# A change to a kernel

A Trainium2 kernel in raw Bass. Each change is traced through the code before it is run; then its result is given, and at the end why.

## The inputs

From the reference program:

~~~python
kernel_name = 'mk_gnn_resnorm_d4_gnn_r64_590b6a'
~~~

The reference program's inputs, by name, type and shape:

~~~text
x: float32 [50000, 256]
src: int32 [25000]
dst: int32 [25000]
edge_type_16: int32 [25000]
edge_type_24: int32 [25000]
edge_weight: float32 [25000]
L0_gnn_W: float32 [256, 512]
L0_gnn_gamma: float32 [256]
L0_gnn_beta: float32 [256]
L1_gnn_W1: float32 [16, 64, 4, 4]
L1_gnn_root1: float32 [256, 256]
L1_gnn_bias1: float32 [256]
L1_gnn_W2: float32 [16, 64, 4, 4]
L1_gnn_root2: float32 [256, 256]
L1_gnn_bias2: float32 [256]
L2_gnn_relation_emb: float32 [24, 256]
L2_gnn_fc_w: float32 [256, 512]
L2_gnn_fc_b: float32 [256]
L3_gnn_W1: float32 [256, 256]
L3_gnn_b1: float32 [256]
L3_gnn_W2: float32 [256, 256]
L3_gnn_b2: float32 [256]
~~~

## The kernel

This version passes the check below. Parts that the changes do not touch are left out, as marked.

~~~python
from contextlib import ExitStack
import numpy as np
import concourse.bass as bass
from concourse import mybir
F32 = mybir.dt.float32
BF16 = mybir.dt.bfloat16
F16 = mybir.dt.float16
I32 = mybir.dt.int32
ALU = mybir.AluOpType
ACT = mybir.ActivationFunctionType
AX = mybir.AxisListType
P = 128
N_NODES, D, N_EDGES = 50000, 256, 25000
TILES = -(-N_NODES // P)
ROWS = TILES * P
RING = 8
# ... lines 17 to 23 stand in the diff
R1, R2 = 16, 24
ROW = D + 2 * R2
# ... lines 26 to 38 stand in the diff
class Graph:
    def __init__(self, sb, name, shares):
        self.meta = sb(f"{name}_meta", [P, ITEMS, FIELDS], F32)
        self.keep = sb(f"{name}_keep", [P, ITEMS], F32)
        if shares:
            self.first = sb(f"{name}_first", [P, ITEMS], F32)
            self.share = sb(f"{name}_share", [P, ITEMS], F32)
        self.table = sb(f"{name}_table", [1, 4, ITEMS], I32)
        self.octet_row = sb(f"{name}_octet_row", [1, ITEMS // OCT], I32)
        self.groups = sb(f"{name}_groups", [1, 1], I32)
    def prepare(self, sb, name):
        self.buckets = {k: sb(f"{name}_{k}", [P, TILES + 1], I32 if k.startswith("int") else F32)
                        for k in ("count", "end", "base", "seed", "int", "int2")}
class Relations:
    def __init__(self, sb):
        self.place = sb("rel_place", [EP, EC], I32)
        self.source = sb("rel_source", [EP, EC], I32)
        self.index = sb("rel_index", [P, CHUNKS], I32)
        self.kind = sb("rel_kind", [1, CHUNKS], I32)
# ... lines 58 to 64 stand in the diff
    def __enter__(self):
        self.ctx.__enter__()
        return self
    def sem(self, name):
        s = self.ctx.enter_context(self.nc.semaphore(f"{self.name}_{name}"))
# ... lines 70 to 73 left out
    def sb(self, name, shape, dt):
        return self.ctx.enter_context(self.nc.sbuf_tensor(f"{self.name}_{name}", shape, dt))
# ... lines 76 to 86 left out
class Landing:
    def __init__(self, sb, name, size=CHUNK_SLOTS * D):
# ... lines 89 to 93 left out
def load_groups(eng, graph):
    return eng.value_load(graph.groups[0:1, 0:1], min_val=-(-TILES // RING), max_val=-(-MAX_ITEMS // RING))
def move_tiles(sp, graph, s, tiles, source, result, target, later=(), lead=0):
# ... lines 97 to 99 left out
    def rows_of(n, field, first_item):
        sp.load(regs[n], graph.table[0:1, field, bass.ds(first_item, RING)])
        return [sp.snap(r, min_val=0, max_val=ALL_ROWS - P) for r in regs[n]]
    def load(stream, row, slot, used=None):
        buffer, origin, loaded, done, _ = stream
# ... lines 105 to 139 left out
def gather_rows(pool, graph, s, index, gathered, source, extra=0, field=OTHER, count=N_NODES, between=None, wide=False, clear=False):
# ... lines 141 to 180 left out
def ring_sems(ph, x_done, g_done="g_done", residual=False):
# ... lines 182 to 193 left out
    def step(self, instruction):
        self.count += 1
        instruction.then_inc(self.sem, 1)
        self.eng.wait_ge(self.sem, self.count)
class Scatter:
    LISTS = 20
    def __init__(self, pool, sems, target, place, source):
        self.pool, self.sems, self.target, self.place, self.source, self.sent = pool, sems, target, place, source, 0
    def send(self, column):
        part = self.sent // self.LISTS
        if part >= 2 and self.sent % self.LISTS == 0:
            self.pool.wait_ge(self.sems[part % 2], part // 2 * self.LISTS * 16)
        self.pool.indirect_dma_start(self.target, bass.IndirectOffsetOnAxis(ap=self.place[:, column:column + 1], axis=0),
                                     self.source(column), None).then_inc(self.sems[part % 2], 16)
        self.sent += 1
    def finish(self):
        for k in range(2):
            sent = sum(n // self.LISTS % 2 == k for n in range(self.sent))
            if sent:
                self.pool.wait_ge(self.sems[k], sent * 16)
# ... lines 214 to 216 left out
        self.iota = sb("iota", [P, TILES + 1], F32)
# ... lines 218 to 220 left out
        self.ones_row = sb("ones_row", [P, TILES + 1], F32)
        self.zero_row = sb("zero_row", [P, TILES + 1], BF16)
        self.ones = sb("ones", [P, P], F32)
        self.ones_b = sb("ones_b", [P, P], BF16)
# ... lines 225 to 227 left out
        self.before = sb("before", [P, P], BF16)
# ... lines 229 to 231 left out
        made, numbered, spared = ph.sem("made"), ph.sem("numbered"), ph.sem("spared")
# ... lines 233 to 260 left out
class Tables:
# ... lines 262 to 270 left out
    def make(self, dve, c, graphs, chain):
        KEEP = self.KEEP
        for o in range(2):
            b = graphs[o].buckets
            n = TILES
            for q in range(ITEM_CHUNKS):
# ... lines 277 to 279 left out
                for what, out in (("base", self.base), ("end", self.end)):
                    chain.step(dve.scalar_tensor_tensor(self.junk[:, 0:n], c.iota[:, 0:n], self.tile_id[:, o, q:q + 1],
                                                        b[what][:, 0:n], ALU.is_equal, ALU.mult,
# ... lines 283 to 286 left out
            chain.step(dve.tensor_scalar(v[:, LOAD, :], self.tile_id[:, o, :], float(TILES - 1), float(P), ALU.min, ALU.mult))
            chain.step(dve.tensor_scalar(v[:, LAST, :], self.end[:], -1.0, 0.0, ALU.add, ALU.max))
            chain.step(dve.tensor_tensor(self.tmp[:], self.end[:], c.item_id[:], ALU.subtract))
            chain.step(dve.tensor_scalar(self.tmp[:], self.tmp[:], 1.0, None, ALU.is_equal))
# ... lines 291 to 294 left out
            chain.step(dve.tensor_scalar(self.gi[:, o:o + 1], b["end"][:, n - 1:n], float(RING - 1), None, ALU.add))
            chain.step(dve.tensor_single_scalar(graphs[o].groups[0:1, 0:1], self.gi[0:1, o:o + 1], RING.bit_length() - 1,
                                                op=ALU.logical_shift_right))
    def turn(self, nc, sp, graphs, item_rows, s_rows, s_table):
# ... lines 299 to 305 left out
        for o in range(2):
            g = graphs[o]
# ... lines 308 to 311 left out
    def number(self, dve, graphs, chain):
        for g in graphs:
            rows = g.table[:, LOAD, :].rearrange("a (o k) -> a o k", k=OCT)
            chain.step(dve.tensor_scalar(g.octet_row[:], rows[:, :, 0], float((TILES - OCT) * P), None, ALU.min))
            chain.step(dve.tensor_tensor(self.rows_on[:], rows, g.octet_row[:].unsqueeze(2).broadcast_to([1, ITEMS // OCT, OCT]),
# ... lines 317 to 339 stand in the diff
        passed_chunks = ph.sb("passed_chunks", [1, CHUNKS, R1], F32)
        chunk_kind = ph.sb("chunk_kind", [1, CHUNKS], F32)
        bucket_i = ph.sb("bucket_i", [EP, 2, EC], I32)
        local_i = ph.sb("local_i", [EP, 2, EC], I32)
        keys = ph.sb("keys", [EP, 2, WIDTH + EC], F32)
        values = going_on[:].rearrange("p r c -> p (r c)")[:, 0:2 * (WIDTH + EC)].rearrange("p (o c) -> p o c", o=2)
        junk = seen[:].rearrange("p r c -> p (r c)")[:, 0:JUNKS * (WIDTH + EC)].rearrange("p (o c) -> p o c", o=JUNKS)
# ... lines 347 to 355 stand in the diff
        s_in, s_dve, s_keys = ph.sem("in"), ph.sem("dve"), ph.sem("keys")
        s_per_row, s_before_row = ph.sem("per_row"), ph.sem("before_row")
        s_hot, s_hist, s_start = ph.sem("hot"), ph.sem("hist"), ph.sem("start")
        s_counts, s_total, s_offset, s_values = (ph.sem(n) for n in ("counts", "total", "offset", "values"))
        s_rank, s_empty = ph.sem("rank"), ph.sem("empty")
        s_int, s_split, s_placed = ph.sem("int"), ph.sem("split"), ph.sem("placed")
        s_rec, s_pads, s_nobody, s_weights = (ph.sem(n) for n in ("rec", "pads", "nobody", "weights"))
        s_tab, s_rows, s_table = ph.sem("tab"), ph.sem("rows"), ph.sem("table")
        s_out, s_rel = ([ph.pool_dma_sem(f"{n}{k}") for k in range(2)] for n in ("out", "rel"))
        tables = Tables(ph, spread)
        def flat(t):
            return t[:].rearrange("p o c -> p (o c)")
        with nc.Block() as block:
            @block.sync
            def _(sp):
                for k, column in enumerate((src, dst, kind16, kind24)):
                    sp.dma_start(raw[:, k, :], column.rearrange("(p c) -> p c", p=EP)).then_inc(s_in, 16)
# ... lines 373 to 379 stand in the diff
                loads = load_weights(nc, sp, s_weights, w, parts, a)
                sp.wait_ge(s_tab, 1)
                tables.turn(nc, sp, graphs, item_rows, s_rows, s_table)
                sp.wait_ge(s_pads, 48)
                sp.wait_ge(s_weights, loads * 16)
            @block.vector
            def _(dve):
                chain = Chain(dve, s_dve)
                dve.tensor_copy(keys[:, :, 0:WIDTH], c.iota[0:EP, :].unsqueeze(1).broadcast_to([EP, 2, WIDTH]))
                dve.wait_ge(s_in, 80)
                for o in range(2):
                    chain.step(dve.tensor_single_scalar(bucket_i[:, o, :], raw[:, o, :], 7, op=ALU.logical_shift_right))
                    dve.tensor_copy(keys[:, o, WIDTH:], bucket_i[:, o, :]).then_inc(s_keys, 1)
                    chain.step(dve.tensor_single_scalar(local_i[:, o, :], raw[:, o, :], P - 1, op=ALU.bitwise_and))
                    dve.tensor_copy(rec[o][:, :, OTHER].bitcast(I32), raw[:, 1 - o, :])
                    dve.tensor_copy(rec[o][:, :, NODE], local_i[:, o, :])
                dve.tensor_copy(rec[1][:, :, KIND], raw[:, 2, :])
                dve.tensor_copy(rec[0][:, :, KIND], raw[:, 3, :])
                dve.memset(rec[0][:, :, MESSAGE], 0.0)
                for o in range(2):
                    chain.step(dve.tensor_copy(rec[o][:, :, WEIGHT], wt[:]))
# ... lines 401 to 422 stand in the diff
                chain.step(dve.tensor_copy(message_i[:], message[:]))
                dve.tensor_copy(rec[1][:, :, MESSAGE].bitcast(I32), message_i[:])
                dve.tensor_single_scalar(message_chunk[:], message_i[:], 7, op=ALU.logical_shift_right)
                chain.step(dve.tensor_single_scalar(message_lane[:], message_i[:], P - 1, op=ALU.bitwise_and))
                dve.scalar_tensor_tensor(relations.place[:], message_lane[:], float(CHUNKS), message_chunk[:],
                                         ALU.mult, ALU.add)
# ... lines 429 to 439 stand in the diff
                    for o in range(2):
                        n = column * 2 + o
                        if n >= JUNKS:
                            dve.wait_ge(s_rank, n + 1 - JUNKS)
                        width = WIDTH + column
# ... lines 445 to 469 stand in the diff
                    b = graphs[o].buckets
                    dve.wait_ge(s_total, o + 1)
                    chain.step(dve.tensor_scalar(b["int"][:], total[o][:], float(P - 1), None, ALU.add))
                    chain.step(dve.tensor_single_scalar(b["int2"][:], b["int"][:], 7, op=ALU.logical_shift_right))
                    chain.step(dve.tensor_scalar(b["count"][:], b["int2"][:], 1.0, None, ALU.max))
                    chain.step(dve.tensor_tensor_scan(b["end"][:], c.ones_row[:], b["count"][:], 0.0, ALU.mult, ALU.add))
                    chain.step(dve.tensor_tensor(b["base"][:], b["end"][:], b["count"][:], ALU.subtract))
                    dve.tensor_scalar(b["seed"][:], b["base"][:], float(P), None, ALU.mult).then_inc(s_start, 1)
                for o in range(2):
                    dve.wait_ge(s_offset, o + 1)
                    dve.tensor_copy(values[:, o, 0:WIDTH], hist[o][0:EP, :]).then_inc(s_values, 1)
# ... lines 481 to 496 stand in the diff
                dve.wait_ge(s_table, 32)
                tables.number(dve, graphs, chain)
# ... lines 499 to 515 stand in the diff
                    pe.wait_ge(s_counts, o + 1)
                    pe.matmul(total[o][:], c.ones_b[0:EP, :], row_counts[:, o, :], start=True, stop=True).then_inc(s_total, 1)
                for o in range(2):
                    pe.matmul(hist[o][0:EP, :], c.before[0:EP, 0:EP], row_counts[:, o, :], start=True, stop=False)
                    pe.wait_ge(s_start, o + 1)
                    pe.matmul(hist[o][0:EP, :], c.ones[0:1, 0:EP], graphs[o].buckets["seed"][0:1, :], start=False, stop=True)\
                        .then_inc(s_offset, 1)
            @block.gpsimd
            def _(pool):
                for g in graphs:
                    pool.memset(g.meta[:, :, NODE:WEIGHT], -1.0)
                    pool.memset(g.meta[:, :, WEIGHT], 0.0).then_inc(s_empty, 1)
                    pool.memset(g.meta[:, :, MESSAGE].bitcast(I32), FAR)
                    pool.memset(g.meta[:, :, OTHER].bitcast(I32), FAR).then_inc(s_empty, 1)
# ... lines 530 to 543 stand in the diff
    eng.wait_ge(sem, value)
    eng.sem_inc(s["passed"], 1)
def one_hot(dve, c, graph, out, item, weight, sem):
    dve.tensor_scalar(out, c.iota[:, 0:P], graph.meta[:, bass.ds(item, 1), NODE],
                      weight, ALU.is_equal, ALU.mult).then_inc(sem, 1)
class Pair:
    def __init__(self, group, n):
# ... lines 551 to 554 left out
        self.both = slice(self.slot, self.slot + 2)
# ... lines 556 to 568 left out
def keep_busy(pe, c, spare, n):
    for _ in range(n):
        pe.matmul(spare, c.ones_b[:], c.zero_row[:], start=True, stop=True)
def run_pairs(eng, graph, steps):
    groups = load_groups(eng, graph)
    for n in range(-max(ahead for _, ahead in steps), 0):
        for step, ahead in steps:
            if n + ahead >= 0:
                step(Pair(0, n + ahead))
    with eng.Fori(0, groups) as g:
# ... lines 579 to 584 left out
        for step, ahead in steps:
# ... lines 586 to 591 left out
class Norm:
    def __init__(self, ph, name, eps, slots=RING):
# ... lines 594 to 610 left out
    def spread(self, act, pair, values):
# ... lines 612 to 622 left out
    def apply(self, act, s, pair, result, values, scale=None, done=None):
        pass_wait(act, s, self.shifted, pair.number + 1)
        for _, k in pair.each():
# ... lines 626 to 629 left out
def mean_layer(nc, c, graph, w, gamma, beta, eps, x_in, x_both, x_out, relations, edges, records, rel_source, landing):
    PAIRS_FIXED = TILES // RING * PAIRS
    with Phase(nc, "l0") as ph:
# ... lines 633 to 637 left out
        index = ph.sb("index", [P, RING, 1], I32)
# ... lines 639 to 645 left out
        s_records, s_sources = ([ph.pool_dma_sem(f"{n}{k}") for k in range(2)] for n in ("records", "sources"))
        inner, outer = Norm(ph, "inner", eps), Norm(ph, "outer", eps)
        with nc.Block() as block:
            @block.sync
            def _(sp):
                store_regs, load_regs = ([sp.alloc_register(f"l0_{n}_{k}") for k in range(RING)] for n in ("store", "load"))
                def rows_of(regs, field, first_item):
                    sp.load(regs, graph.table[0:1, field, bass.ds(first_item, RING)])
                    return [sp.snap(r, min_val=0, max_val=ALL_ROWS - P) for r in regs]
# ... lines 655 to 663 left out
                with sp.Fori(0, hops) as g:
# ... lines 665 to 674 left out
                    sp.wait_ge(s["stored"][slot], (hops * 2 + 1) * 16)
                    sp.sem_inc(s["passed"], 1)
                for slot in range(HOP):
                    sp.wait_ge(in_both[slot], (hops + 1) * 16)
# ... lines 679 to 685 stand in the diff
                    for n in range(pair * SCATTERS_LATER // PAIRS_FIXED, (pair + 1) * SCATTERS_LATER // PAIRS_FIXED):
                        if n < EC:
                            by_dst.send(n)
                        elif SOURCES_BEFORE + n - EC < EC:
                            sources.send(SOURCES_BEFORE + n - EC)
                gather_rows(pool, graph, s, index, gathered, x_in, extra=2, between=between, wide=True, clear=True)
                by_dst.finish()
                sources.finish()
                assert by_dst.sent == EC and sources.sent == EC - SOURCES_BEFORE
            @block.vector
            def _(dve):
                def make(pair):
                    for j, k in pair.each():
                        one_hot(dve, c, graph, hot[:, k, :], j, graph.meta[:, bass.ds(j, 1), WEIGHT], s["made"])
                def accumulate(pair):
                    for j, k in pair.each():
# ... lines 702 to 706 left out
                        one_hot(dve, c, graph, hot[:, (k + 2) % RING, :], j + 2, graph.meta[:, bass.ds(j + 2, 1), WEIGHT],
# ... lines 708 to 730 left out
                dve.memset(landing.slots(CHUNK_SLOTS)[:, RING:, :], 0.0).then_inc(s["rest_cleared"], 1)
# ... lines 732 to 769 left out
def count_edges_and_message(nc, c, graphs, all_node_rows, relations, records, rel_source, name, blocks, x_in, messages, landing):
    HALF = RING // 2
# ... lines 772 to 774 left out
    PAIRS_ALL = CHUNKS // 2
    graph, node_rows = graphs[1], all_node_rows[1]
    assert LOOKED <= PAIRS_ALL
    with Phase(nc, name) as ph:
        R = CHUNK_RING
        wide = ph.sb("wide", [P, 2, R1, P], F32)
        gathered, message = landing.slots(CHUNK_SLOTS), ph.sb("message", [P, R, D], F32)
# ... lines 782 to 784 left out
        total = ph.sb("total", [P, R1, ITEMS], F32)
# ... lines 786 to 795 left out
        s = {k: ph.sem(k) for k in ("made", "counted", "taken", "zeroed", "passed", "name_turned", "named", "named_out",
                                    "summed", "hot_t", "kind2", "looked", "own", "shared", "chain", "last", "meta", "indexed",
# ... lines 798 to 800 left out
        s_g = [ph.pool_dma_sem(f"g{k}") for k in range(CHUNK_SLOTS // 2)]
        with nc.Block() as block:
            @block.sync
            def _(sp):
# ... lines 805 to 808 left out
                    sp.dma_start(rows[:, 2 * pair:2 * pair + 2, :], message[:, 2 * n:2 * n + 2, :]).then_inc(s_stored[n], 16)
                def load_names(g):
                    if g >= 2:
                        sp.wait_ge(s["hot_t"], g - 1)
# ... lines 813 to 819 stand in the diff
                    sp.dma_start(all_node_rows[1 - o].rearrange("(q p) n -> p q n", p=P),
                                 names[:, o * ITEM_CHUNKS:(o + 1) * ITEM_CHUNKS, :]).then_inc(s["named_out"], 16)
                sp.wait_ge(s["named_out"], 32)
                for g in range(2):
# ... lines 824 to 829 left out
                with sp.Fori(COUNTED // 2, (groups + 1) // 2) as both:
                    for h in range(2):
                        first = sp.snap((both + 1) * 2 * RING + h * RING, min_val=0, max_val=ITEMS - RING)
# ... lines 833 to 838 left out
                for n in range(R // 2):
                    sp.wait_ge(s_stored[n], CHUNKS // R * 16)
                sp.wait_ge(s["wide"], 16)
            @block.gpsimd
            def _(pool):
# ... lines 844 to 846 left out
                for chunk in range(CHUNKS):
                    slot = chunk % CHUNK_SLOTS
                    if chunk >= CHUNK_SLOTS:
                        pool.wait_ge(s["turned"], (chunk - CHUNK_SLOTS) // 2 + 1)
# ... lines 851 to 854 left out
            def _(dve):
                def kinds(out, item, n):
                    return dve.tensor_tensor(out, graph.meta[:, bass.ds(item, n), KIND].unsqueeze(2).broadcast_to([P, n, R1]),
                                             c.iota[:, 0:R1].unsqueeze(1).broadcast_to([P, n, R1]), ALU.is_equal)
                def make(item, half):
                    quad = slice(half * HALF, (half + 1) * HALF)
                    dve.tensor_tensor(hot[:, quad, :], graph.meta[:, bass.ds(item, HALF), NODE].unsqueeze(2).broadcast_to([P, HALF, P]),
                                      c.iota[:, 0:P].unsqueeze(1).broadcast_to([P, HALF, P]), ALU.is_equal)
                    kinds(kind[:, quad, :], item, HALF).then_inc(s["made"], 1)
# ... lines 864 to 869 left out
                def look(j, h, lap):
                    dve.wait_ge(row_in[h], (lap + 1) * 16)
                    dve.sem_inc(s["passed"], 1)
                    dve.tensor_scalar(hot_t[:, h], row[:, h], c.item_id[:, 0:1], None, ALU.is_equal).then_inc(s["hot_t"], 1)
# ... lines 874 to 888 left out
                dve.wait_ge(s["meta"], 16)
# ... lines 890 to 921 left out
                dve.tensor_scalar(graph.share[:], graph.share[:], 1.0, None, ALU.max).then_inc(s["chain"], 1)
# ... lines 923 to 951 left out
            def _(pe):
                regs = [pe.alloc_register(f"kind_{name}_{k}") for k in range(R)]
                last_regs = [pe.alloc_register(f"last{k}") for k in range(RING)]
                def turn(pair):
                    n = pair % (CHUNK_SLOTS // 2)
                    pe.wait_ge(s_g[n], (pair // (CHUNK_SLOTS // 2) + 1) * 32)
# ... lines 958 to 991 left out
                pe.wait_ge(s["meta"], 16)
# ... lines 993 to 1021 left out
def message_phase(nc, c, relations, name, blocks, x_in, messages, landing):
    with Phase(nc, name) as ph:
        R = CHUNK_RING
# ... lines 1025 to 1030 left out
        s_wide, s_turned, s_xt, s_product, s_message, s_out = (
# ... lines 1032 to 1034 left out
        s_g = [ph.pool_dma_sem(f"g{k}") for k in range(CHUNK_SLOTS // 2)]
        laps = CHUNKS // R
        with nc.Block() as block:
# ... lines 1038 to 1051 left out
            def _(pool):
                limit = pool.alloc_register(f"limit_{name}")
                pool.reg_mov(limit, N_NODES - 1)
                for chunk in range(CHUNKS):
                    slot = chunk % CHUNK_SLOTS
                    if chunk >= CHUNK_SLOTS:
                        pool.wait_ge(s_turned, (chunk - CHUNK_SLOTS) // 2 + 1)
# ... lines 1059 to 1120 left out
def relation_layer(nc, c, graph, name, root, bias, eps, x_in, messages, x_out, landing, residual=None, project=None):
# ... lines 1122 to 1386 left out
class InverseRoot:
# ... lines 1388 to 1392 left out
    def guess(self, act, shift, pair):
        pair.wait(act, self.have_v)
        act.activation(self.log[:, pair.both], self.v[:, pair.both], ACT.Ln, scale=float(2 ** LN_SCALE)).then_inc(self.logged, 1)
# ... lines 1396 to 1431 left out
        for step, ahead in steps:
# ... lines 1433 to 1438 left out
def part(step, n):
    return lambda o: step(o, n)
OWN_FIRST, OWN_LAST = 0, OCT
def attention_hop(nc, c, graph, name, node_rows, w, x_in, x_out, landing, residual=None):
# ... lines 1443 to 1446 left out
    with Phase(nc, name) as ph:
# ... lines 1448 to 1513 left out
        with nc.Block() as block:
            @block.sync
            def _(sp):
# ... lines 1517 to 1541 left out
                def load_heads(octet):
# ... lines 1543 to 1546 left out
                    sp.dma_start(head[:, octet.both, :], tiles[:, :, D + R2:]).then_inc(in_head[octet.half], 16)
# ... lines 1548 to 1596 left out
            def _(pool):
# ... lines 1598 to 1611 left out
                def gather(octet):
                    for h in range(2):
                        quad = slice(h * 4, h * 4 + 4)
# ... lines 1615 to 1656 left out
            def _(dve):
# ... lines 1658 to 1673 left out
                def scores(o):
# ... lines 1675 to 1677 left out
                    dve.tensor_tensor(both[:], ps_a, gathered[:, o.both, D:D + R2], ALU.add).then_inc(s["both"], 1)
# ... lines 1679 to 1693 left out
                def add_self(o, h):
                    at = slots_of(dve, dve_regs)
# ... lines 1696 to 1749 left out
                def add_residual(o):
                    at = slots_of(dve, dve_regs)
# ... lines 1752 to 1836 left out
            def _(pe):
# ... lines 1838 to 1849 left out
                def own_rows(o, n):
                    at = slots_of(pe, own_regs)
# ... lines 1852 to 1873 left out
                def spread(o):
# ... lines 1875 to 1890 left out
                def look_up(o):
# ... lines 1892 to 1897 left out
                    at = slots_of(pe, pe_regs)
# ... lines 1899 to 1942 left out
class WeightParts:
    def __init__(self, sb):
        self.fc = sb("fc", [P, 2, 2 * D + 1], F32)
        self.rel = sb("rel", [P, 2, R2], F32)
        self.bias2 = sb("bias2", [P, D], F32)
def load_weights(nc, sp, s_weights, w, parts, a):
# ... lines 1949 to 1962 left out
    for dst, src in loads:
        sp.dma_start(dst, src).then_inc(s_weights, 16)
    with nc.allow_non_contiguous_dma(reason="256 values once"):
        sp.dma_start(parts.fc[:, :, 2 * D:], a["L2_gnn_fc_b"].rearrange("(b p o) -> p b o", p=P, o=1)).then_inc(s_weights, 16)
    return len(loads) + 1
def combine_weights(nc, c, w, parts, graph, records):
    with Phase(nc, "weights") as ph:
        ps_h = ph.ps("h", [P, 2 * D])
        ps_t = ph.ps("t", [P, 2 * D])
        s_in, s_v, s_fc = ph.sem("in"), ph.sem("v"), ph.sem("fc")
        fc, rel = parts.fc, parts.rel
# ... lines 1974 to 1980 stand in the diff
                chain = Chain(dve, s_v)
                dve.memset(w.eps[:], EPS)
                dve.memset(w.shift[:], float(np.log(2.0) * LN_SCALE / 2))
                chain.step(dve.tensor_tensor(w.l3_bias[:], w.l3_bias[:], parts.bias2[:], ALU.add))
                dve.wait_ge(s_fc, 1)
                chain.step(dve.tensor_copy(w.heads[:].rearrange("p f r -> p (f r)"), ps_h[:, 0:4 * R2]))
                chain.step(dve.tensor_copy(w.heads_bias[:], ps_t[:, 0:R2].unsqueeze(1).broadcast_to([P, OCT, R2])))
            @block.tensor
            def _(pe):
                for f in range(2):
                    for side in range(2):
                        out = ps_h[:, (f * 2 + side) * R2:(f * 2 + side + 1) * R2]
# ... lines 1993 to 1995 left out
                for b in range(2):
                    last = pe.matmul(ps_t[:, 0:R2], fc[:, b, 2 * D:].broadcast_to([P, P]), rel[:, b, :], start=(b == 0), stop=(b == 1))
                last.then_inc(s_fc, 1)
def build(nc, a, out):
    def dram(name, shape, dt=F32):
        return nc.dram_tensor(name, shape, dt).ap()
    with ExitStack() as ctx:
        def sb(name, shape, dt):
            return ctx.enter_context(nc.sbuf_tensor(name, shape, dt))
# ... lines 2005 to 2011 stand in the diff
        node_rows = [dram(f"node_rows{o}", (ITEMS, P), F16) for o in range(2)]
        x1, h, x3 = (dram(n, (ALL_ROWS, D)) for n in ("x1", "h", "x3"))
        x2, z = (dram(n, (ALL_ROWS, ROW)) for n in ("x2", "z"))
        with ExitStack() as first:
# ... lines 2016 to 2019 left out
            edges = Edges(sb_first)
            make_constants(nc, c)
            with ExitStack() as prep:
                def sb_prep(name, shape, dt):
                    return prep.enter_context(nc.sbuf_tensor(name, shape, dt))
                for g, n in zip(graphs, ("src", "dst")):
                    g.prepare(sb_prep, n)
                parts = WeightParts(sb_prep)
                sort_edges(nc, c, [a[n] for n in ("src", "dst", "edge_type_16", "edge_type_24", "edge_weight")],
                           graphs, relations, edges, item_records, item_rows, rel_source, w, parts, a)
                combine_weights(nc, c, w, parts, by_src, item_records[0])
            landing = Landing(sb_first, "first")
            mean_layer(nc, c, by_src, w.l0, w.gamma, w.beta, w.eps, a["x"], a["x_both"], x1, relations, edges,
                       item_records[1], rel_source, landing)
            count_edges_and_message(nc, c, graphs, node_rows, relations, item_records[1], rel_source, "ma", a["L1_gnn_W1"], x1,
                                    messages, landing)
            relation_layer(nc, c, by_dst, "l1a", w.root[0], w.bias[0], w.eps, x1, messages, h, landing)
            message_phase(nc, c, relations, "mb", a["L1_gnn_W2"], h, messages, landing)
            relation_layer(nc, c, by_dst, "l1b", w.root[1], w.bias[1], w.eps, h, messages, x2, landing, residual=x1,
                           project=w.heads)
        landing = Landing(sb, "last", HOP * ROW)
        attention_hop(nc, c, by_src, "l2a", node_rows[0], w, x2, z, landing)
        attention_hop(nc, c, by_src, "l2b", node_rows[0], w, z, x3, landing, residual=x2)
        interaction_layer(nc, c, by_dst, w.l3[0], w.l3[1], w.l3_bias, w.eps, x3, out, landing)
def laid_out(inputs):
    a = {k: np.asarray(v) for k, v in inputs.items()}
# ... lines 2046 to 2051 stand in the diff
    for k in ("L1_gnn_W1", "L1_gnn_W2"):
        wide = np.zeros((32, 4, 2, R1, 32, 4), np.float32)
        for b in range(32):
            wide[b, :, :, :, b, :] = a[k].reshape(R1, 2, 32, 4, 4)[:, :, b].transpose(2, 1, 0, 3)
        a[k] = wide.reshape(P, 2, R1, P)
    return {k: np.ascontiguousarray(v) for k, v in a.items()}
def kernel(**inputs):
# ... lines 2059 to 2062 left out
    aps = {k[3:]: nc.dram_tensor(k, v.shape, mybir.dt.from_np(v.dtype), kind="ExternalInput").ap()
# ... lines 2064 to 2068 left out
~~~

## The check

Each version is built for the chip and then run in the instruction-level simulator with its race detector on. The run must end, and the outputs must be finite and agree with the reference within bounds. A version can fail by a data race, a semaphore race, a deadlock, NaN or inf, wrong values, a read of memory that it has not written, or a refusal by the build. The simulator fills memory that was never written with NaN and refuses most reads of bytes that still belong to an earlier tile.

## Change 1, to the kernel above

~~~diff
--- before.py
+++ after.py
@@ -17,7 +17,8 @@
 HOP, OCT = 16, 8
 ALL_ROWS = ROWS + HOP * P
 PAIRS = RING // 2
-EP, EC = 125, 200
+EP, EC = P, 196
+NO_NODE = TILES * P
 MAX_ITEMS = TILES + N_EDGES // P
 ITEM_CHUNKS = -(-(MAX_ITEMS + 3 * RING) // P)
 ITEMS = ITEM_CHUNKS * P
@@ -26,13 +27,14 @@
 GROUP = 32
 CHUNK_RING = 8
 CHUNK_SLOTS = 24
-CHUNKS = -(-(N_EDGES // P + R1) // CHUNK_SLOTS) * CHUNK_SLOTS
+CHUNKS = -(-(N_EDGES // P + R1 + 1) // CHUNK_SLOTS) * CHUNK_SLOTS
 MESSAGES = CHUNKS * P
 EPS = 1e-5
 FAR = 1 << 20
-SOURCES_BEFORE = 100
+SOURCES_BEFORE = 104
 SCATTERS_LATER = 2 * EC - SOURCES_BEFORE
-assert EP * EC == N_EDGES and max(R1, R2) < GROUP
+RECORD_ROW = 1024
+assert EP * EC >= N_EDGES and max(R1, R2) < GROUP and ITEMS <= RECORD_ROW
 OTHER, NODE, KIND, WEIGHT, MESSAGE = range(5)
 FIELDS = 5
 LOAD, STORE, LAST, SLOT = range(4)
@@ -58,7 +60,7 @@
 class Edges:
     def __init__(self, sb):
         self.records = sb("dst_records", [EP, EC, FIELDS], F32)
-        self.place = sb("dst_place", [EP, EC], I32)
+        self.places = sb("places", [EP, 2, EC], I32)
 class Phase:
     def __init__(self, nc, name):
         self.nc, self.name, self.sems, self.ctx = nc, name, [], ExitStack()
@@ -317,23 +319,26 @@
                                          ALU.subtract))
             chain.step(dve.tensor_single_scalar(g.table[:, SLOT, :].rearrange("a (o k) -> a o k", k=OCT), self.rows_on[:], 7,
                                                 op=ALU.logical_shift_right))
+def by_item(records):
+    return records.rearrange("(p i) f -> p i f", p=P)[:, 0:ITEMS, :]
 def sort_edges(nc, c, arrays, graphs, relations, edges, item_records, item_rows, rel_source, w, parts, a):
     src, dst, kind16, kind24, weight = arrays
-    QUAD, WIDTH, JUNKS = RING // 2, TILES + 1, 4
-    FIRST_RANKS = 128
+    BATCH, WIDTH, JUNKS = 7, TILES + 1, 4
+    FIRST_RANKS = 126
+    RELATIONS = R1 + 1
+    assert EC % BATCH == 0
     with Phase(nc, "sort") as ph:
         raw = ph.sb("raw", [EP, 4, EC], I32)
         wt = ph.sb("wt", [EP, EC], F32)
         rec = [ph.sb("rec", [EP, EC, FIELDS], F32), edges.records]
-        place = [ph.sb("place", [EP, EC], I32), edges.place]
         nobody = ph.sb("nobody", [P, CHUNKS], I32)
-        spread = ph.sb("in_relation", [P, R1 * EC], F32)
+        spread = ph.sb("in_relation", [P, RELATIONS * EC], F32)
         in_relation = spread[0:EP, :].rearrange("p (r c) -> p r c", c=EC)
-        going_on = ph.sb("going_on", [EP, R1, EC], F32)
-        seen = ph.sb("seen", [EP, R1, EC], F32)
-        per_row = ph.sb("per_row", [EP, R1], BF16)
-        chunks_i, chunks_i2 = ph.sb("chunks_i", [P, R1], I32), ph.sb("chunks_i2", [P, R1], I32)
-        chunks, last_chunk, first_place = (ph.sb(k, [P, R1], F32) for k in ("chunks", "last_chunk", "first_place"))
+        going_on = ph.sb("going_on", [EP, RELATIONS, EC], F32)
+        seen = ph.sb("seen", [EP, RELATIONS, EC], F32)
+        per_row = ph.sb("per_row", [EP, RELATIONS], BF16)
+        chunks_i, chunks_i2 = ph.sb("chunks_i", [P, RELATIONS], I32), ph.sb("chunks_i2", [P, RELATIONS], I32)
+        chunks, last_chunk, first_place = (ph.sb(k, [P, RELATIONS], F32) for k in ("chunks", "last_chunk", "first_place"))
         message = ph.sb("message", [EP, EC], F32)
         message_i, message_chunk, message_lane = (ph.sb(k, [EP, EC], I32) for k in ("message_i", "message_chunk",
                                                                                    "message_lane"))
@@ -347,9 +352,8 @@
         row_counts = ph.sb("row_counts", [EP, 2, WIDTH], BF16)
         rank_f = spread[0:EP, WIDTH:WIDTH + 2 * EC].rearrange("p (o c) -> p o c", o=2)
         rank_i = ph.sb("rank_i", [EP, 2, EC], I32)
-        item_i = ph.sb("item_i", [EP, 2, EC], I32)
-        lane_i = ph.sb("lane_i", [EP, 2, EC], I32)
-        onehot = ph.sb("onehot", [P, 2, RING, WIDTH], BF16)
+        lane_i, item_i = ph.sb("lane_i", [EP, 2, EC], I32), ph.sb("item_i", [EP, 2, EC], I32)
+        onehot = ph.sb("onehot", [P, 2, BATCH, WIDTH], BF16)
         ps_rel = ph.ps("rel", [P, 2 * D])
         hist = [ph.ps(f"hist{o}", [P, TILES + 1]) for o in range(2)]
         total = [ph.ps(f"total{o}", [P, TILES + 1]) for o in range(2)]
@@ -373,7 +377,7 @@
                 sp.dma_start(wt[:], weight.rearrange("(p c) -> p c", p=EP)).then_inc(s_in, 16)
                 sp.wait_ge(s_empty, 4)
                 for o in range(2):
-                    sp.dma_start(item_records[o].rearrange("(p i) f -> p i f", p=P), graphs[o].meta[:])\
+                    sp.dma_start(by_item(item_records[o]), graphs[o].meta[:])\
                         .then_inc(s_pads, 16)
                 sp.wait_ge(s_nobody, 1)
                 sp.dma_start(rel_source.rearrange("(p c) o -> p (c o)", p=P), nobody[:]).then_inc(s_pads, 16)
@@ -401,22 +405,22 @@
                 dve.memset(going_on[:], 1.0)
                 dve.tensor_copy(relations.source[:], raw[:, 0, :])
                 chain.step(dve.tensor_tensor(in_relation,
-                                             rec[1][:, :, KIND].unsqueeze(1).broadcast_to([EP, R1, EC]),
-                                             c.iota[0:EP, 0:R1].unsqueeze(2).broadcast_to([EP, R1, EC]), ALU.is_equal))
+                                             rec[1][:, :, KIND].unsqueeze(1).broadcast_to([EP, RELATIONS, EC]),
+                                             c.iota[0:EP, 0:RELATIONS].unsqueeze(2).broadcast_to([EP, RELATIONS, EC]), ALU.is_equal))
                 chain.step(dve.memset(going_on[:, :, 0:1], 0.0))
                 chain.step(dve.tensor_tensor_scan(seen[:].rearrange("p r c -> p (r c)"),
                                                   going_on[:].rearrange("p r c -> p (r c)"),
                                                   in_relation.rearrange("p r c -> p (r c)"), 0.0, ALU.mult, ALU.add))
                 dve.tensor_copy(per_row[:], seen[:, :, EC - 1]).then_inc(s_per_row, 1)
                 dve.wait_ge(s_before_row, 1)
-                chain.step(dve.tensor_scalar(chunks_i[:], ps_rel[:, R1:2 * R1], float(P - 1), None, ALU.add))
+                chain.step(dve.tensor_scalar(chunks_i[:], ps_rel[:, RELATIONS:2 * RELATIONS], float(P - 1), None, ALU.add))
                 chain.step(dve.tensor_single_scalar(chunks_i2[:], chunks_i[:], 7, op=ALU.logical_shift_right))
                 chain.step(dve.tensor_copy(chunks[:], chunks_i2[:]))
-                chain.step(dve.tensor_tensor_scan(last_chunk[:], c.ones_row[:, 0:R1], chunks[:], 0.0, ALU.mult, ALU.add))
+                chain.step(dve.tensor_tensor_scan(last_chunk[:], c.ones_row[:, 0:RELATIONS], chunks[:], 0.0, ALU.mult, ALU.add))
                 chain.step(dve.tensor_tensor(chunks[:], last_chunk[:], chunks[:], ALU.subtract))
                 chain.step(dve.tensor_scalar(chunks[:], chunks[:], float(P), -1.0, ALU.mult, ALU.add))
-                chain.step(dve.tensor_tensor(first_place[0:EP, :], chunks[0:EP, :], ps_rel[0:EP, 0:R1], ALU.add))
-                chain.step(dve.tensor_tensor(seen[:], seen[:], first_place[0:EP, :].unsqueeze(2).broadcast_to([EP, R1, EC]),
+                chain.step(dve.tensor_tensor(first_place[0:EP, :], chunks[0:EP, :], ps_rel[0:EP, 0:RELATIONS], ALU.add))
+                chain.step(dve.tensor_tensor(seen[:], seen[:], first_place[0:EP, :].unsqueeze(2).broadcast_to([EP, RELATIONS, EC]),
                                              ALU.add))
                 chain.step(dve.tensor_tensor(seen[:], seen[:], in_relation, ALU.mult))
                 chain.step(dve.tensor_reduce(message[:], seen[:].rearrange("p r c -> p c r"), AX.X, ALU.add))
@@ -429,11 +433,11 @@
                 dve.drain().then_inc(s_rec, 1)
                 dve.wait_ge(s_keys, 2)
                 def find_buckets():
-                    with dve.Fori(0, EC // RING) as g:
-                        for k in range(RING):
-                            dve.wait_ge(s_hist, (g * RING + k) * 2 + 2)
+                    with dve.Fori(0, EC // BATCH) as g:
+                        for k in range(BATCH):
+                            dve.wait_ge(s_hist, (g * BATCH + k) * 2 + 2)
                             for o in range(2):
-                                at = dve.snap(g * RING + (o * (WIDTH + EC) + WIDTH + k))
+                                at = dve.snap(g * BATCH + (o * (WIDTH + EC) + WIDTH + k))
                                 dve.tensor_scalar(onehot[0:EP, o, k, :], c.iota16[0:EP, :], flat(keys)[:, bass.ds(at, 1)],
                                                   None, ALU.is_equal).then_inc(s_hot, 1)
                 def find_rank(column):
@@ -445,25 +449,23 @@
                         dve.scalar_tensor_tensor(junk[:, n % JUNKS, 0:width], keys[:, o, 0:width],
                                                  keys[:, o, width:width + 1], values[:, o, 0:width], ALU.is_equal, ALU.mult,
                                                  accum_out=rank_f[:, o, column:column + 1]).then_inc(s_rank, 1)
-                def place_part(quad, part):
-                    at = slice(quad * QUAD, (quad + 1) * QUAD)
+                def place_part(batch, part):
+                    at = slice(batch * BATCH, (batch + 1) * BATCH)
                     if part == 0:
-                        dve.wait_ge(s_rank, (quad + 1) * QUAD * 2)
+                        dve.wait_ge(s_rank, (batch + 1) * BATCH * 2)
                         dve.tensor_copy(rank_i[:, :, at], rank_f[:, :, at]).then_inc(s_int, 1)
                     elif part == 1:
-                        dve.wait_ge(s_int, quad + 1)
+                        dve.wait_ge(s_int, batch + 1)
                         dve.tensor_single_scalar(item_i[:, :, at], rank_i[:, :, at], 7, op=ALU.logical_shift_right)\
                             .then_inc(s_split, 1)
                         dve.tensor_single_scalar(lane_i[:, :, at], rank_i[:, :, at], P - 1, op=ALU.bitwise_and)\
                             .then_inc(s_split, 1)
                     else:
-                        dve.wait_ge(s_split, quad * 2 + 2)
-                        for o in range(2):
-                            dve.scalar_tensor_tensor(place[o][:, at], lane_i[:, o, at], float(ITEMS), item_i[:, o, at],
-                                                     ALU.mult, ALU.add).then_inc(s_placed, 1)
-                chain.step(dve.memset(values[:, :, WIDTH:], 1.0))
+                        dve.wait_ge(s_split, batch * 2 + 2)
+                        dve.scalar_tensor_tensor(edges.places[:, :, at], lane_i[:, :, at], float(RECORD_ROW),
+                                                 item_i[:, :, at], ALU.mult, ALU.add).then_inc(s_placed, 1)
                 find_buckets()
-                dve.wait_ge(s_hist, 2 * (EC + RING))
+                dve.wait_ge(s_hist, 2 * (EC + BATCH))
                 for o in range(2):
                     dve.tensor_copy(row_counts[:, o, :], hist[o][0:EP, :]).then_inc(s_counts, 1)
                 for o in range(2):
@@ -481,16 +483,16 @@
                 dve.wait_ge(s_values, 2)
                 for column in range(EC):
                     find_rank(column)
-                    quad, part = column // QUAD - 1, column % QUAD
-                    if quad >= 0 and part < 3:
-                        place_part(quad, part)
+                    batch, part = column // BATCH - 1, column % BATCH
+                    if batch >= 0 and part < 3:
+                        place_part(batch, part)
                     if column == FIRST_RANKS - 1:
                         tables.make(dve, c, graphs, chain)
                         dve.drain().then_inc(s_tab, 1)
                 for part in range(3):
-                    place_part(EC // QUAD - 1, part)
+                    place_part(EC // BATCH - 1, part)
                 chain.step(dve.tensor_tensor(passed_chunks[:],
-                                             last_chunk[0:1, :].unsqueeze(1).broadcast_to([1, CHUNKS, R1]),
+                                             last_chunk[0:1, 0:R1].unsqueeze(1).broadcast_to([1, CHUNKS, R1]),
                                              c.iota[0:1, 0:CHUNKS].unsqueeze(2).broadcast_to([1, CHUNKS, R1]), ALU.is_le))
                 chain.step(dve.tensor_reduce(chunk_kind[:], passed_chunks[:], AX.X, ALU.add))
                 dve.tensor_scalar(relations.kind[:], chunk_kind[:], float(R1 - 1), None, ALU.min)
@@ -499,17 +501,17 @@
             @block.tensor
             def _(pe):
                 pe.wait_ge(s_per_row, 1)
-                pe.matmul(ps_rel[0:EP, 0:R1], c.before[0:EP, 0:EP], per_row[:], start=True, stop=True)
-                pe.matmul(ps_rel[:, R1:2 * R1], c.ones_b[0:EP, :], per_row[:], start=True, stop=True).then_inc(s_before_row, 1)
+                pe.matmul(ps_rel[0:EP, 0:RELATIONS], c.before[0:EP, 0:EP], per_row[:], start=True, stop=True)
+                pe.matmul(ps_rel[:, RELATIONS:2 * RELATIONS], c.ones_b[0:EP, :], per_row[:], start=True, stop=True).then_inc(s_before_row, 1)
                 pe.wait_ge(s_keys, 2)
-                for _ in range(RING):
+                for _ in range(BATCH):
                     for o in range(2):
                         pe.matmul(hist[o][:], c.zeros_b[0:EP, :], c.zero_row[0:EP, :], start=True, stop=True)\
                             .then_inc(s_hist, 1)
-                with pe.Fori(0, EC // RING) as g:
-                    for k in range(RING):
+                with pe.Fori(0, EC // BATCH) as g:
+                    for k in range(BATCH):
                         for o in range(2):
-                            pe.wait_ge(s_hot, (g * RING + k) * 2 + (o + 1))
+                            pe.wait_ge(s_hot, (g * BATCH + k) * 2 + (o + 1))
                             pe.matmul(hist[o][0:EP, :], c.ident_b[0:EP, 0:EP], onehot[0:EP, o, k, :], start=False, stop=True,
                                       skip_group_check=True).then_inc(s_hist, 1)
                 for o in range(2):
@@ -530,14 +532,14 @@
                 pool.memset(nobody[:], FAR).then_inc(s_nobody, 1)
                 pool.wait_ge(s_pads, 48)
                 sources = Scatter(pool, s_rel, rel_source[:], relations.place, lambda column: relations.source[:, column:column + 1])
-                records = Scatter(pool, s_out, item_records[0][:], place[0], lambda column: rec[0][:, column, :])
+                records = Scatter(pool, s_out, item_records[0][:], edges.places[:, 0, :], lambda column: rec[0][:, column, :])
                 pool.wait_ge(s_rec, 1)
                 for column in range(SOURCES_BEFORE):
                     sources.send(column)
-                for quad in range(EC // QUAD):
-                    pool.wait_ge(s_placed, 2 * quad + 2)
-                    for q in range(QUAD):
-                        records.send(quad * QUAD + q)
+                for batch in range(EC // BATCH):
+                    pool.wait_ge(s_placed, batch + 1)
+                    for q in range(BATCH):
+                        records.send(batch * BATCH + q)
                 records.finish()
                 sources.finish()
 def pass_wait(eng, s, sem, value):
@@ -679,7 +681,7 @@
                     sp.sem_inc(s["passed"], 1)
             @block.gpsimd
             def _(pool):
-                by_dst = Scatter(pool, s_records, records[:], edges.place, lambda column: edges.records[:, column, :])
+                by_dst = Scatter(pool, s_records, records[:], edges.places[:, 1, :], lambda column: edges.records[:, column, :])
                 sources = Scatter(pool, s_sources, rel_source[:], relations.place,
                                   lambda column: relations.source[:, column:column + 1])
                 def between(pair):
@@ -813,7 +815,7 @@
                     sp.dma_start(row[:, g % 2], node_rows[g * RING:(g + 1) * RING, :].partition_broadcast(P))\
                         .then_inc(row_in[g % 2], 16)
                 sp.dma_start(relations.index[:], rel_source.rearrange("(p c) o -> p (c o)", p=P)).then_inc(s["indexed"], 16)
-                sp.dma_start(graph.meta[:], records.rearrange("(p i) f -> p i f", p=P)).then_inc(s["meta"], 16)
+                sp.dma_start(graph.meta[:], by_item(records)).then_inc(s["meta"], 16)
                 sp.dma_start(wide[:], blocks).then_inc(s["wide"], 16)
                 sp.wait_ge(s["named"], 2 * ITEM_CHUNKS)
                 for o in range(2):
@@ -1974,7 +1976,7 @@
         with nc.Block() as block:
             @block.sync
             def _(sp):
-                sp.dma_start(graph.meta[:], records.rearrange("(p i) f -> p i f", p=P)).then_inc(s_in, 16)
+                sp.dma_start(graph.meta[:], by_item(records)).then_inc(s_in, 16)
                 sp.wait_ge(s_in, 16)
             @block.vector
             def _(dve):
@@ -2005,7 +2007,7 @@
         c, w = Constants(sb), Weights(sb)
         graphs = [Graph(sb, "by_src", False), Graph(sb, "by_dst", True)]
         by_src, by_dst = graphs
-        item_records = [dram(f"item_records{o}", (P * ITEMS, FIELDS)) for o in range(2)]
+        item_records = [dram(f"item_records{o}", (P * RECORD_ROW, FIELDS)) for o in range(2)]
         rel_source = dram("rel_source_rows", (MESSAGES, 1), I32)
         messages = dram("messages", (MESSAGES, D))
         item_rows = [(dram(f"rows_i{o}", (3, ITEMS), I32), dram(f"rows_f{o}", (ITEMS,))) for o in range(2)]
@@ -2046,6 +2048,8 @@
     x = np.zeros((ALL_ROWS, D), np.float32)
     x[:N_NODES] = a["x"]
     a["x"] = x
+    for k, other in (("src", NO_NODE), ("dst", NO_NODE), ("edge_type_16", R1), ("edge_type_24", R2), ("edge_weight", 0)):
+        a[k] = np.concatenate([a[k], np.full(EP * EC - N_EDGES, other, a[k].dtype)])
     a["x_both"] = np.concatenate([x, x.reshape(-1, P, 2, P).transpose(0, 3, 2, 1).reshape(ALL_ROWS, D)], axis=1)
     for k in ("L0_gnn_W", "L2_gnn_relation_emb", "L3_gnn_W1", "L3_gnn_W2"):
         a[k] = a[k].T
~~~

### Trace

1. The diff, in order.
- Constants: EP, EC go from 125, 200 to 128, 196 (25088 slots, 88 of them padding). NO_NODE = 391*128 = 50048. CHUNKS gets +1, SOURCES_BEFORE is 104, RECORD_ROW is 1024.
- `edges.place` becomes `places` [128, 2, 196].
- `by_item`; BATCH 7 replaces QUAD 4 and RING 8; RELATIONS = 17; sizes of `spread`, `going_on`, `seen`, `per_row` and the chunk tiles.
- `onehot` has 7 slots, and the pads store goes through `by_item`.
- The relation arithmetic uses 17 columns of `ps_rel`.
- `find_buckets`, `place_part`, one `s_placed` per batch; `chain.step(dve.memset(values[:, :, WIDTH:], 1.0))` is removed.
- The rank loop, the `passed_chunks` slice, the PE histogram loop, the Pool scatters.
- The readers of `records`, the DRAM size, and host padding.

2. Constants. 128*196 = 25088 >= 25000. MAX_ITEMS = 391+195 = 586, ITEM_CHUNKS = ceil(610/128) = 5, ITEMS = 640 <= 1024. CHUNKS: 195+16+1 = 212, rounded to 216, the same as before. Real relations need at most floor((25000+16*127)/128) = 211 chunks and the 88 pads one more, so 212 fit.

3. Padding edges. Bucket 50048>>7 = 391 is the last of WIDTH = 392 columns. `end[:, n - 1:n]` with n = 391 leaves it out of the count behind the groups, and its seed starts after all real items, so the pad item is at most about 586, inside the row of 1024. KIND is 16 or 24 and WEIGHT 0. OTHER 50048 exceeds the default `count=N_NODES`; the gather lines are left out. Nothing printed makes a pad harm a real item.

4. Relation hunk. `ps_rel[:, 0:17]` and `[:, 17:34]` lie within 512 columns. Both matmuls are single start/stop groups, so clearing written bits between them loses no partial sum. `seen[:, :, EC - 1]` counts at most 196, which bf16 holds exactly. `last_chunk[0:1, 0:R1]` matches [1, CHUNKS, 16].

5. Histogram semaphores. Seven zeroing pairs give `s_hist` = 14. For column n, DVE waits 2n+2: n = 0 needs 2; n = 7 needs 16, which is 14 plus both matmuls of column 0, so slot 0 is free; n = 195 needs 392. The final wait is 2*(196+7) = 406 = 14+392. PE waits `s_hot` at 2n+o+1, up to 392. 196/7 = 28 whole trips. The loop closes without a stall.

6. Placement. Batch 0 is placed at columns 7, 8, 9, with `s_rank` >= 14 already due from columns 0..6. `s_split` reaches 2 per batch. One instruction writes both sides of `places`, incrementing `s_placed` once, and Pool waits batch+1: 1, ..., 28. The largest place is 127*1024+639 = 130687, below 2^24 and below 131072 rows. `rank_f` takes columns 392..783 of 3332; `junk` takes 4*588 = 2352 of 3332.

7. The removed memset. `values` is a view of `going_on`: row o occupies flat o*588 to o*588+587, of which 0..391 are histogram offsets and 392..587 the per-edge weights. `dve.tensor_copy(values[:, o, 0:WIDTH], hist[o][0:EP, :])` writes only the first part. Who now writes the second? The only other writers printed are `dve.memset(going_on[:], 1.0)` and `dve.memset(going_on[:, :, 0:1], 0.0)`; the scan only reads it. So the bytes are initialised and ordered by the chain, and no NaN arises.

8. What values are left there? The zeros of `going_on` stand at flat r*196: 0, 196, 392, 588, 784, 980, 1176. Row 0 of `values` starts its weights at 392, a zero. Row 1 starts them at 588+392 = 980, also a zero. The others below 1176 fall in histogram columns and are overwritten. Thus `values[:, 0, 392] = values[:, 1, 392] = 0`, and columns 393..587 hold 1.

9. Does any rank use that element? `find_rank` sums `values[:, o, 0:width]` where `keys[:, o, 0:width]` equals the current key, with `width = WIDTH + column`. Column 0 stops at 392, so it takes only the offset. Column 1 uses 0:393, which includes element 392, the weight of the edge in column 0. Suppose column 0 has bucket 5 with offset 640, and column 50 of the same row is the next in bucket 5. Its rank should be 641. The sum is 640 + 0 = 640. A third such edge at column 120 gets 641 rather than 642. At column 195 the same element is still in range.

10. Consequence. Rank 640 gives item 5, lane 0 to both columns 0 and 50, so both records scatter to one row of `item_records`. One record is lost, and the last slot of that row's range keeps its pad values. Were the nodes evenly spread, a row's column 0 would meet another of its bucket among 195 edges over 391 buckets with probability about 1-(390/391)^195, near 0.39. That is about 50 lost records of 128 rows on a side so spread.

11. Is this first seen as a race? The two scatters come in different columns on alternating semaphores, with part reuse only every two lists of 20. The Trainium skill, on DMA, says two DMAs are unordered without a completion wait, so which record survives is open unless such a wait stands between the two. The passing kernel already issues such overlapping scatters onto the whole target; whether the detector resolves row indices is not shown. The loss happens under either order.

12. Remaining places. `by_item` reads only 0:640 of each 1024-row stripe, exactly what the pad store wrote. In `mean_layer`, SCATTERS_LATER = 392-104 = 288: 196 `by_dst` sends, then `sources` columns 104..195, as the assertion demands. Host padding matches the [128, 196] loads.

13. Weighing. Semaphore counts, shapes and ranges hold. The missing memset leaves a zero in column 0's weight on both sides, because 2*196 = 392 = WIDTH, so ranks collide on every schedule and edges vanish from mean, relation and attention sums. The forecast is finite but wrong values; a reported race on the colliding rows is the lesser possibility.

Verdict before the run: it gives wrong values (chance of passing: 5 in 100).

### Result

The version failed with a data race.

~~~text
RaceCondition: Single-core race (core 0)
WRITE(item_records0) without proper synchronization with prior op WRITE(item_records0) that updates sort_out0 to 16, but this WRITE only waited on sort_out0 >= 0. Both are SDMA packets (numbered per (queue, engine) ring, over the whole run, in the order their producers registered them): prior is packet #104 on SWDGE queue 0 (qPoolDynamic) engine 13; current is packet #106 on SWDGE queue 0 (qPoolDynamic) engine 13: same ring (engine 13), but no packet from #104 up to (not including) #106 carries DMB or WB, and a bit on the later packet itself orders nothing before it. Remedy: DMB or WB on the e [cut]
Prior Instruction I-1972 :  PL DMACopy out=[dt.float32@item_records0_set:[[5, 131072], [1, 5]]] in=[dt.float32@sort_rec_set:[[980, 128], [1, 5]], dt.int32@places_set:[[392, 128], [1, 1]], R[Pool_last_index_1970]] queue=qPoolDynamic mode=Copy oob_is_err=True cce_op=AluOpType.bypass single_packet=False ant_dge_precooked=False  update:S[sort_out0]+=16
Current Instruction I-1978 :  PL DMACopy out=[dt.float32@item_records0_set:[[5, 131072], [1, 5]]] in=[dt.float32@sort_rec_set+10:[[980, 128], [1, 5]], dt.int32@places_set+2:[[392, 128], [1, 1]], R[Pool_last_index_1976]] queue=qPoolDynamic mode=Copy oob_is_err=True cce_op=AluOpType.bypass single_packet=False ant_dge_precooked=False  update:S[sort_out0]+=16
~~~

## Trying a fix

Steps 7 to 10 found it. I-1972 is source column 0; I-1978, at `sort_rec_set+10` and `places_set+2`, is column 2. Their equal places come from the zero weight at `values[:, 0, 392]`. The deleted memset must again write ones, which also mends side 1.

~~~diff
--- before.py
+++ after.py
@@ -465,4 +465,5 @@
                         dve.scalar_tensor_tensor(edges.places[:, :, at], lane_i[:, :, at], float(RECORD_ROW),
                                                  item_i[:, :, at], ALU.mult, ALU.add).then_inc(s_placed, 1)
+                chain.step(dve.memset(values[:, :, WIDTH:], 1.0))
                 find_buckets()
                 dve.wait_ge(s_hist, 2 * (EC + BATCH))
~~~

Every earlier edge of a bucket now counts one, so real and padding edges get distinct places and the scatters no longer meet. The scan that reads `going_on` ends before the memset, and the chain's wait orders the memset before the ranks. No space or fixed semaphore count changes. The remaining risk is a fault hidden behind the race: padding edges with OTHER 50048 pass through gathers whose lines are left out. That weighs little against a pass. Chance of passing: 86 in 100.

The patched version passed the check.

The pass confirms that the restored memset removes the duplicate places on this input; it was not run on a chip. It cures the fault, adding one awaited DVE step and giving up only the change's removal of that line. The try's "must again write ones" asks for more than is needed: of the weights only flat 392 and 980 held 0, so a memset of `values[:, :, WIDTH:WIDTH + 1]` would supply them. No other printed place needs mending.

## Why change 1 failed

The rule: two DMAs issued by Pool that write the same bytes need a completion wait or an explicit Pool drain between them. The message shows it for two packets of one ring, and the Trainium skill's DMA page says the same engine and queue do not order DMAs. Before the change the memset made every weight 1, so ranks and rows were distinct and no wait was needed.

A chip would be harmed: one record is overwritten in either order (not run).

The trace in hindsight. Steps 7 to 10 reach the real cause. Step 11 went wrong in "The passing kernel already issues such overlapping scatters onto the whole target". Those scatters overlap only in the declared target; their rows are distinct. Its next words, "whether the detector resolves row indices is not shown", held before the run.

The printed code narrowed the question: in the passing kernel `send` issues up to 40 scatters before its first wait, all with `self.target` as destination, and the race detector accepts them. So it either goes by the rows actually written or does not compare such scatters at all. The failing message, and the pass of the patched version with those scatters still unordered, show the first, under which the duplicate rows of columns 0 and 2 are an unordered write pair.

Step 11's "alternating semaphores" also misleads: the semaphore alternates after every 20 sends, so columns 0 to 19 share one.

Step 13 ranked wrong values first, though the collision itself occurs in the sort phase, long before any output is compared.

To carry over. When a change lets two scatter DMAs with no wait between them compute the same destination row, forecast a write-write race before wrong values, if the passing kernel's equally unordered scatters to distinct rows are accepted. When a view reuses a buffer, check which values its former owner leaves in every element that is read.
